# A change to a kernel

A Trainium2 kernel in Tile. Each change is traced through the code before it is run; then its result is given, and at the end why.

## The inputs

From the reference program:

~~~python
kernel_name = 'mk_conv_attn_hybrid_d4_conv_nhwc96_1f976d'
~~~

The reference program's inputs, by name, type and shape:

~~~text
x: float32 [4, 64, 64, 96]
L0_conv_in_proj_w: float32 [384, 96]
L0_conv_conv_w: float32 [192, 1, 3, 3]
L0_conv_conv_b: float32 [192]
L0_conv_x_proj_weight: float32 [4, 38, 192]
L0_conv_dt_projs_weight: float32 [4, 192, 6]
L0_conv_dt_projs_bias: float32 [4, 192]
L0_conv_A_logs: float32 [768, 16]
L0_conv_Ds: float32 [768]
L0_conv_out_norm_w: float32 [192]
L0_conv_out_norm_b: float32 [192]
L0_conv_out_proj_w: float32 [96, 192]
L1_conv_in_proj_w: float32 [768, 192]
L1_conv_conv_w: float32 [384, 1, 3, 3]
L1_conv_conv_b: float32 [384]
L1_conv_x_proj_w: float32 [4, 44, 384]
L1_conv_dt_w: float32 [4, 384, 12]
L1_conv_dt_b: float32 [4, 384]
L1_conv_A_logs: float32 [1536, 16]
L1_conv_Ds: float32 [1536]
L1_conv_out_norm_w: float32 [384]
L1_conv_out_norm_b: float32 [384]
L1_conv_out_proj_w: float32 [192, 384]
L2_attn_Wqkv: float32 [96, 288]
L2_attn_bqkv: float32 [288]
L2_attn_Wff: float32 [96, 96]
L2_attn_bff: float32 [96]
L2_ffn_W1: float32 [384, 96]
L2_ffn_b1: float32 [384]
L2_ffn_W2: float32 [96, 384]
L2_ffn_b2: float32 [96]
L3_attn_Wqkv: float32 [96, 288]
L3_attn_bqkv: float32 [288]
L3_attn_Wff: float32 [96, 96]
L3_attn_bff: float32 [96]
L3_ffn_W1: float32 [384, 96]
L3_ffn_b1: float32 [384]
L3_ffn_W2: float32 [96, 384]
L3_ffn_b2: float32 [96]
~~~

## The kernel

This version passes the check below. Parts that the changes do not touch are left out, as marked.

~~~python
from contextlib import ExitStack
import concourse.bass as bass
import concourse.tile as tile
from concourse import mybir
F32 = mybir.dt.float32
F16 = mybir.dt.float16
F8 = mybir.dt.float8e5
AF = mybir.ActivationFunctionType
ALU = mybir.AluOpType
AX = mybir.AxisListType
PSUM = bass.MemoryType.PSUM
DRAM = bass.MemoryType.DRAM
ET = mybir.EngineType
IN_ORDER = {ET.PE, ET.DVE, ET.Activation, ET.Pool}
NB, HH, WW, CH = 4, 64, 64, 96
LTOK = HH * WW
WF = WW // 2 + 1
NST = 16
C, P = 3, 128
SM = 512
LATE, BURST = "late", "burst"
RATES = [0.67, 1.37, 2.22, 1.62, 1.62, 1.62]
EXP_LN = "natural_log_exp_and_others"
class Cfg:
    def __init__(self, pre, NI, KI, NR, nat, R, parts, rows, segs, eps):
        self.pre = pre
        self.NI, self.PI, self.KI = NI, P // NI, KI
        self.DI = C * self.PI
        self.NR, self.L, self.nat = NR, NR * 64, nat
        self.R, self.M = R, R + 2 * NST
        self.parts = parts
        self.rows = [(sum(rows[:i]), n) for i, n in enumerate(rows)]
        self.segs = [(sum(segs[:i]), n) for i, n in enumerate(segs)]
        self.eps = eps
CFG0 = Cfg("l0", 2, 1, HH, 0, 6, [(0, 32), (32, 64)], [8] * 8, [512] * 8, 1e-5)
CFG1 = Cfg("l1", 1, 2, WF, 1, 12, [(0, WF)], [8, 8, 6, 6, 5], [512, 512, 384, 384, 320], 1e-5)
def spread(flat, n, inner):
    return flat.rearrange("p (r i) -> p i r", i=inner)
class Env:
    def __init__(self, tc, psum):
        self.tc, self.nc, self.psum = tc, tc.nc, psum
        self.later, self.task, self.wants = [], None, None
    def defer(self, fn):
        self.later.append(fn)
    def pool(self, name):
        return self.tc.tile_pool(name=name, bufs=1, reuse_waits="tile")
    def start(self, task):
        self.finish()
        self.task, self.wants = task, None
    def step(self, kind):
        later, self.later = self.later, []
        for fn in later:
            fn()
        if self.task is None or self.wants not in (None, kind):
            return False
        try:
            self.wants = next(self.task)
        except StopIteration:
            assert not self.later
            self.task = None
        return True
    def finish(self):
        while self.task is not None:
            self.step(self.wants)
class Block:
    def __init__(self, tc, pool, cfg, w, ident, dram):
        self.tc, self.nc, self.cfg, self.dram, self.w = tc, tc.nc, cfg, dram, w
        self.ident = ident
        nc = tc.nc
        def load(name, shape, src=None):
            t = pool.tile(list(shape), F32, name=f"{cfg.pre}_{name}", tag=f"{cfg.pre}{name}")
            nc.sync.dma_start(out=t, in_=w[name] if src is None else src)
            return t
        self.xpw = load("xpw", (P, C, 4, cfg.NI * cfg.M))
        self.dtw = load("dtw", (cfg.NI * cfg.M, 4, C * P))
        self.dtb = load("dtb", (P, C, 4))
        self.conv_b = load("conv_b", (P, C))
        self.lnw = load("lnw", (P, C))
        self.lnb = load("lnb", (P, C))
        self.mean_w = load("mean_w", (P, P))
        self.A = load("alog", (P, C, 4, NST))
        nc.scalar.activation(self.A, self.A, AF.Exp)
        nc.vector.tensor_scalar(self.A, self.A, -1.0, None, ALU.mult)
        self.eps = pool.tile([P, 1], F32, name=cfg.pre + "_eps", tag=cfg.pre + "eps")
        nc.vector.memset(self.eps, cfg.eps)
        self.skip = pool.tile([P, C, P], F32, name=cfg.pre + "_skip", tag=cfg.pre + "skip")
        self.diag = dram.tile([P, C, 9, P], F32, name=cfg.pre + "_diagd", tag=cfg.pre + "diagd")
        with tc.tile_pool(name=cfg.pre + "ini", bufs=1) as ip:
            ds = ip.tile([P, C, 4], F32, name=cfg.pre + "_ds", tag="ds")
            nc.sync.dma_start(out=ds, in_=w["ds"])
            dsum = ip.tile([P, C], F32, name=cfg.pre + "_dsum", tag="dsum")
            nc.vector.tensor_reduce(dsum, ds, AX.X, ALU.add)
            convw = ip.tile([P, C, 9], F32, name=cfg.pre + "_convw", tag="convw")
            nc.sync.dma_start(out=convw, in_=w["conv_w"])
            for c in range(C):
                nc.vector.tensor_scalar(self.skip[:, c, :], ident, dsum[:, c : c + 1], None, ALU.mult)
                diag = ip.tile([P, 9, P], F32, name=f"{cfg.pre}_diag{c}", tag="diag", bufs=2)
                for t in range(9):
                    nc.vector.tensor_scalar(diag[:, t, :], ident, convw[:, c, t : t + 1], None, ALU.mult)
                nc.sync.dma_start(out=self.diag[:, c], in_=diag)
    def dram_tile(self, name, shape, g, bufs=2):
        pre = self.cfg.pre
        return self.dram.tile(list(shape), F32, name=f"{pre}_{name}_{g}", tag=f"{pre}{name}", bufs=bufs)
    def in_proj(self, out, wi, half, xin, n):
        cfg = self.cfg
        for i in range(cfg.NI):
            for ki in range(cfg.KI):
                self.nc.tensor.matmul(
                    out[i * cfg.PI : (i + 1) * cfg.PI, :n],
                    wi[:, ki, half, :],
                    xin[:, max(i, ki), :n],
                    start=(ki == 0),
                    stop=(ki == cfg.KI - 1),
                )
    def project(self, E, g, xf, out):
        nc, tc, cfg = self.nc, self.tc, self.cfg
        L, NR = cfg.L, cfg.NR
        u = [self.dram_tile(f"u{j}", (P, C, L), g) for j in range(2)]
        gz = self.dram_tile("gz", (P, C, L), g)
        out.update(u=u, gz=gz)
        PR = max(b - a for a, b in cfg.parts)
        with E.pool(f"{cfg.pre}pj{g}") as sp:
            for c in range(C):
                diag = sp.tile([P, 9, P], F32, name=f"{cfg.pre}_dg_{g}_{c}", tag="diag")
                nc.sync.dma_start(out=diag, in_=self.diag[:, c])
                wi = sp.tile([CH, cfg.KI, 2, cfg.PI], F32, name=f"{cfg.pre}_wi_{g}_{c}", tag="wi", bufs=2)
                nc.sync.dma_start(out=wi, in_=self.w["inw"][:, :, :, c, :])
                for p0, p1 in cfg.parts:
                    nm = f"{cfg.pre}_{g}_{c}_{p0}"
                    pr = p1 - p0
                    def load(r, n, what):
                        x = sp.tile([CH, 2, 512], F32, name=f"xi{what}_{nm}_{r}", tag="xin", bufs=2)
                        nc.sync.dma_start(out=x[:, :, : n * 64], in_=xf[:, :, r * 64 : (r + n) * 64])
                        return x
                    def visits(blocks, half, done):
                        nxt = load(*blocks[0], half)
                        for b, (r, n) in enumerate(blocks):
                            x, nxt = nxt, load(*blocks[b + 1], half) if b + 1 < len(blocks) else None
                            pi = E.psum(f"pi{half}_{nm}_{r}")
                            self.in_proj(pi, wi, half, x, n * 64)
                            E.defer(lambda r=r, n=n, pi=pi: done(r, n, pi))
                            yield
                    pad = sp.tile([P, PR + 2, 66], F32, name=f"pad_{nm}", tag="pad")
                    nc.gpsimd.memset(pad[:, : pr + 2, 0:1], 0.0)
                    nc.gpsimd.memset(pad[:, : pr + 2, 65:66], 0.0)
                    if p0 == 0:
                        nc.gpsimd.memset(pad[:, 0, :], 0.0)
                    if p1 == NR:
                        nc.gpsimd.memset(pad[:, pr + 1, :], 0.0)
                    def to_pad(r, n, pi):
                        nc.scalar.copy(
                            pad[:, r - p0 + 1 : r - p0 + 1 + n, 1:65],
                            pi[:, : n * 64].rearrange("p (r w) -> p r w", w=64),
                        )
                    lo, hi = max(p0 - 1, 0), min(p1 + 1, NR)
                    blocks = [(r, min(8, hi - r)) for r in range(lo, hi, 8)]
                    if blocks[-1][1] < 4 and len(blocks) > 1:
                        cut = hi - lo
                        k = len(blocks)
# ... lines 160 to 162 left out
                    uh = sp.tile([P, PR * 64], F32, name=f"uh_{nm}", tag="h", bufs=2)
                    def to_u(r, n, pc):
                        nc.scalar.activation(
                            uh[:, (r - p0) * 64 : (r - p0 + n) * 64], pc[:, : n * 64], AF.Identity,
                            bias=self.conv_b[:, c : c + 1],
                        )
# ... lines 169 to 190 left out
                    ut = sp.tile([P, 64, PR], F32, name=f"ut_{nm}", tag="h", bufs=2)
                    for w in range(0, 64, 8):
                        yield LATE
                        nc.gpsimd.tensor_copy(
                            ut[:, w : w + 8, :pr],
                            uh[:, : pr * 64].rearrange("p (r w) -> p w r", w=64)[:, w : w + 8, :],
# ... lines 197 to 201 left out
                    zh = sp.tile([P, PR * 64], F32, name=f"zh_{nm}", tag="h", bufs=2)
                    def to_z(r, n, pz):
                        nc.scalar.copy(zh[:, (r - p0) * 64 : (r - p0 + n) * 64], pz[:, : n * 64])
                    yield from visits([(r, n) for r, n in cfg.rows if p0 <= r < p1], 1, to_z)
                    yield BURST
# ... lines 207 to 210 left out
    def gated(self, E, g, io, out_proj):
# ... lines 212 to 214 left out
        with E.pool(f"{cfg.pre}nm{g}") as sp:
            wo = sp.tile([P, C, self.w["wo"].shape[2]], F32, name=f"{cfg.pre}_wo_{g}", tag="wo")
            nc.sync.dma_start(out=wo, in_=self.w["wo"])
            tiles = [
                (b, i, r + i, min(2, n - i)) for b, (r, n) in enumerate(cfg.rows) for i in range(0, n, 2)
            ]
            def load(b, i, r, n):
                nm = f"{cfg.pre}_{g}_{r}"
                yt = sp.tile([P, 2, 2, C * P], F32, name=f"yt_{nm}", tag="yt", bufs=2)
                nc.sync.dma_start(
                    out=yt[: n * 64, 0], in_=yn[:, r * 64 : (r + n) * 64, :].rearrange("k t c -> t k c")
                )
                for m in range(n):
                    nc.sync.dma_start(out=yt[m * 64 : (m + 1) * 64, 1], in_=yo[r + m])
                ut = sp.tile([P, C, P], F32, name=f"ut_{nm}", tag="ut", bufs=2)
                nc.sync.dma_start(out=ut[:, :, : n * 64], in_=u[:, :, r * 64 : (r + n) * 64])
                return yt, ut
# ... lines 232 to 234 left out
            for b, (r, nr) in enumerate(cfg.rows):
                n = nr * 64
                nm = f"{cfg.pre}_{g}_{r}"
                z = sp.tile([P, C, 512], F32, name=f"zb_{nm}", tag="zb")
                nc.sync.dma_start(out=z[:, :, :n], in_=gz[:, :, r * 64 : r * 64 + n])
                y = sp.tile([P, C, 512], F32, name=f"yb_{nm}", tag="yb")
                for i in range(0, nr, 2):
                    m = min(2, nr - i) * 64
                    yt, ut = nxt
                    more = next(todo, None)
                    nxt = load(*more) if more else None
                    ps = E.psum(f"py_{nm}_{i}")[:, : C * P].rearrange("p (c t) -> p c t", c=C)
                    for c in range(C):
# ... lines 248 to 251 left out
                    for c in range(C):
                        for k in range(4):
                            nc.tensor.matmul(
# ... lines 255 to 257 left out
                                start=False,
                                stop=(c == C - 1 and k == 3),
                                is_transpose=True,
                            )
                        if c < C - 1:
                            yield
                    E.defer(lambda i=i, m=m, ps=ps, y=y: nc.scalar.copy(y[:, :, i * 64 : i * 64 + m], ps[:, :, :m]))
                    yield
                pm = E.psum(f"pm_{nm}")
# ... lines 267 to 273 left out
                sq = sp.tile([P, C, 512], F32, name=f"sq_{nm}", tag="sq")
# ... lines 275 to 281 left out
                ln = sp.tile([P, 512], F32, name=f"ln_{nm}", tag="ln")
# ... lines 283 to 296 left out
class Phase:
    def __init__(self, blk, g, io, side, rate):
        self.blk, self.g, self.io, self.side, self.rate = blk, g, io, side, rate
class Seg:
    def __init__(self, ph, k, a, S, first, last):
        self.ph, self.blk, self.cfg = ph, ph.blk, ph.blk.cfg
        self.k, self.a, self.S, self.first, self.last = k, a, S, first, last
        self.rev = k >= 2
        self.nm = f"{self.cfg.pre}_{ph.g}_{k}_{a}"
        self.blocks = [(t, min(P, S - t)) for t in range(0, S, P)]
        full = S // P
        self.runs = [(0, full, P)] + ([(full, full + 1, S % P)] if S % P else [])
        self.bx, self.b, self.c = {}, {}, {}
class Step:
    def __init__(self, z, q, c):
        self.z, self.q, self.c = z, q, c
        self.nm = f"{z.nm}_{q}_{c}"
def scans(tc, ctx, phases, ident):
    nc = tc.nc
    NBK = SM // P
    NQ = NST // 4
    sp = ctx.enter_context(tc.tile_pool(name="scan", bufs=1))
    ps = ctx.enter_context(tc.tile_pool(name="scanps", bufs=1, space=PSUM))
    E = Env(tc, lambda name: ps.tile([P, 512], F32, name=name, tag="ms"))
    segs = []
    for ph in phases:
        for k in (0, 2, 1, 3):
            order = ph.blk.cfg.segs[::-1] if k >= 2 else ph.blk.cfg.segs
            segs += [Seg(ph, k, a, S, i == 0, i == len(order) - 1) for i, (a, S) in enumerate(order)]
    def prepare(z):
        blk, cfg, k, S, nm = z.blk, z.cfg, z.k, z.S, z.nm
        rows = cfg.NI * cfg.M
        def room():
            return ps.tile([P, 512], F32, name=f"pp_{nm}", tag="pp")
        z.u = u = sp.tile([P, C, SM], F32, name=f"us_{nm}", tag="us")
        nc.sync.dma_start(out=u[:, :, :S], in_=z.ph.io["u"][k % 2][:, :, z.a : z.a + S])
        z.xd = blk.dram_tile("xd", (rows, SM), nm, bufs=4)
        yield
        yield
        px = room()
        for c in range(C):
            nc.tensor.matmul(px[:rows, :S], blk.xpw[:, c, k, :], u[:, c, :S], start=(c == 0), stop=(c == C - 1))
        yield
        xs = sp.tile([P, SM], F32, name=f"xs_{nm}", tag="xs", bufs=2)
        nc.scalar.copy(xs[:rows, :S], px[:rows, :S])
        nc.sync.dma_start(out=z.xd[:, :S], in_=xs[:rows, :S])
        yield
        z.delta = sp.tile([P, C, SM], F32, name=f"delta_{nm}", tag="delta", bufs=2)
        for c in range(C):
            pd = room()
            nc.tensor.matmul(pd[:, :S], blk.dtw[:, k, c * P : (c + 1) * P], xs[:rows, :S], start=True, stop=True)
            yield
            nc.scalar.activation(z.delta[:, c, :S], pd[:, :S], AF.Identity, bias=blk.dtb[:, c, k : k + 1])
        yield BURST
        nc.scalar.activation(z.delta[:, :, :S], z.delta[:, :, :S], AF.Softplus)
        nc.scalar.preload_act_table_set(EXP_LN)
        yield
        pb = room()
        pbv = pb[:, : NBK * rows].rearrange("p (b m) -> p b m", b=NBK)
        for i, (t, n) in enumerate(z.blocks):
            nc.tensor.transpose(pbv[:n, i, :], xs[:rows, t : t + n], ident[:rows, :rows])
        z.bt = sp.tile([P, NBK, rows], F32, name=f"bt_{nm}", tag=f"bt{cfg.pre}", bufs=2)
        yield
        for lo, hi, n in z.runs:
            nc.scalar.copy(z.bt[:n, lo:hi, :], pbv[:n, lo:hi, :])
        yield
        yield
        z.du = sp.tile([P, C, SM], F32, name=f"du_{nm}", tag="du", bufs=2)
        nc.vector.tensor_tensor(z.du[:, :, :S], z.delta[:, :, :S], u[:, :, :S], ALU.mult)
        yield
        z.dut = sp.tile([P, NBK, C, P], F32, name=f"dut_{nm}", tag="dut", bufs=2)
        for c in range(C):
            pt = room().rearrange("p (b d) -> p b d", b=NBK)
            for i, (t, n) in enumerate(z.blocks):
                nc.tensor.transpose(pt[:n, i, :], z.du[:, c, t : t + n], ident)
            yield
            for lo, hi, n in z.runs:
                nc.scalar.copy(z.dut[:n, lo:hi, c], pt[:n, lo:hi, :])
    def broadcast(z, n, what):
        cfg, S = z.cfg, z.S
        NI, PI = cfg.NI, cfg.PI
        t = sp.tile([P, 2, SM], F32, name=f"bc{what}_{z.nm}_{n}", tag=f"bc{what}", bufs=2 + 2 * what)
        for i in range(NI):
            r = i * cfg.M + cfg.R + what * NST + n
            nc.sync.dma_start(
                out=t[i * PI : (i + 1) * PI, :, :S],
                in_=z.xd[r : r + 2, :S].rearrange("(o n) l -> o n l", o=1).to_broadcast([PI, 2, S]),
            )
        return t
    def fetch(z, q):
        z.c[q] = [broadcast(z, 4 * q + 2 * j, 1) for j in range(2)]
        z.b[q] = broadcast(z, 4 * q + 2, 0)
    def make_bx(z, q):
        NI, PI, M, R = z.cfg.NI, z.cfg.PI, z.cfg.M, z.cfg.R
        for j in range(2):
            t = sp.tile([P, NBK, C, P], F32, name=f"bx_{z.nm}_{q}_{j}", tag="bx", bufs=4)
            z.bx[q, j] = t
            for b, (_, n) in enumerate(z.blocks):
                for i in range(NI):
                    m = i * M + R + 4 * q + j
                    ch = slice(i * PI, (i + 1) * PI)
                    nc.scalar.activation(
                        t[:n, b, :, ch], z.dut[:n, b, :, ch], AF.Copy, scale=z.bt[:n, b, m : m + 1]
                    )
                    yield
    def take(gen, n):
        for _ in range(n):
            next(gen, None)
    def drain(gen):
        for _ in gen:
            pass
    def room(st, j):
        return ps.tile([P, 512], F32, name=f"ab_{st.nm}_{j}", tag="ab", bufs=3)
    def transposed(st, j):
        pb = room(st, j)
        for b, (t, n) in enumerate(st.z.blocks):
            nc.tensor.transpose(pb[:, t : t + n], st.z.bx[st.q, j][:n, b, st.c], ident[:n, :n])
        return pb
    def exp(out, st, n):
        z = st.z
        nc.scalar.activation(
            out, z.delta[:, st.c, : z.S], AF.Exp, scale=z.blk.A[:, st.c, z.k, n : n + 1]
        )
    def front_x(st):
        st.ax = sp.tile([P, 2, SM], F32, name=f"ax_{st.nm}", tag="ax", bufs=2)
        for j in range(2):
            exp(st.ax[:, j, : st.z.S], st, 4 * st.q + j)
    def front_y(st, j):
        st.ay[j] = room(st, 2 + j)
        exp(st.ay[j][:, : st.z.S], st, 4 * st.q + 2 + j)
    def front_b(st):
        S = st.z.S
        st.hy = sp.tile([P, 2, SM], F32, name=f"hy_{st.nm}", tag="hy")
        du = st.z.du[:, st.c : st.c + 1, :S].to_broadcast([P, 2, S])
        nc.gpsimd.tensor_tensor(st.hy[:, :, :S], du, st.z.b[st.q][:, :, :S], ALU.mult)
    def scan(st, h, j, a, b, n):
        z = st.z
        step = -1 if z.rev else 1
        nc.vector.tensor_tensor_scan(
            h[:, j, : z.S][:, ::step],
            a[:, : z.S][:, ::step],
            b[:, : z.S][:, ::step],
            0.0 if z.first else z.state[st.c][:, n : n + 1],
            ALU.mult,
            ALU.add,
        )
    def keep_state(st, h, n0):
        z = st.z
        if not z.last:
            e = 0 if z.rev else z.S - 1
            nc.scalar.copy(
                z.state[st.c][:, n0 : n0 + 2].rearrange("p (j o) -> p j o", o=1), h[:, :, e : e + 1]
            )
    def accumulate(st, hc, n0):
        z = st.z
        for j in range(2):
            blocks = list(enumerate(z.blocks))
            for b, (t, n) in blocks[:: 1 - 2 * j]:
                nc.tensor.matmul(
                    z.acc[st.c][:n, b, :],
                    hc[:, j, t : t + n],
                    ident,
                    start=(n0 + j == 0 and b == 0),
                    stop=(n0 + j == NST - 1 and b == 0),
                    is_transpose=True,
                )
    def open_segment(z, before):
        if z.first:
            z.state = [
                sp.tile([P, NST], F32, name=f"state_{z.nm}_{c}", tag=f"state{c}", bufs=2) for c in range(C)
            ]
        else:
            z.state = before.state
        z.acc = [
            ps.tile([P, 512], F32, name=f"acc_{z.nm}_{c}", tag=f"acc{c}").rearrange("p (b d) -> p b d", b=NBK)
            for c in range(C)
        ]
    def close_chunk(st):
        z, c = st.z, st.c
        y = sp.tile([P, NBK, P], F32, name=f"y_{st.nm}", tag="y", bufs=2)
        for lo, hi, n in z.runs:
            nc.scalar.copy(y[:n, lo:hi], z.acc[c][:n, lo:hi])
            t = z.a + lo * P
            nc.sync.dma_start(
                out=z.ph.io["y"][z.k % 2][z.k // 2, t : t + (hi - lo) * n, c * P : (c + 1) * P].rearrange(
                    "(b p) d -> p b d", p=n
                ),
                in_=y[:n, lo:hi],
            )
    steps = [Step(z, q, c) for z in segs for q in range(NQ) for c in range(C)]
    none = iter(())
    with tc.manual_schedule(engines=IN_ORDER):
        drain(prepare(segs[0]))
        drain(make_bx(segs[0], 0))
        fetch(segs[0], 0)
        st = steps[0]
        st.px, st.ay = [transposed(st, j) for j in range(2)], {}
        front_x(st)
        front_b(st)
        front_y(st, 0)
        bgen, pgen, pwants, at, due = none, none, None, 0, 0.0
        def prepare_more(kind):
            nonlocal pwants
            if pwants not in (None, kind):
                return False
            pwants = next(pgen, LATE)
            return True
        def slot(kind):
            nonlocal due
            prepare_more(None)
            due = min(due + st.z.ph.rate / 2, 2.0)
            ran = True
            while ran and due >= 1.0:
                ran = E.step(kind)
                due -= ran
        def burst():
            if pwants is BURST:
                return prepare_more(BURST)
            if E.wants is BURST:
                E.step(BURST)
                return True
            return False
        for i, st in enumerate(steps):
            z, q, c, S = st.z, st.q, st.c, st.z.S
            nxt = steps[i + 1] if i + 1 < len(steps) else None
            if q == 0 and c == 0:
                after = segs[at + 1] if at + 1 < len(segs) else None
                if at == 0 or z.ph is not segs[at - 1].ph:
                    z.ph.io["y"] = [z.blk.dram_tile(f"y{j}", (2, z.cfg.L, C * P), z.ph.g) for j in range(2)]
                    E.start(z.ph.side(E))
                open_segment(z, segs[at - 1] if at else None)
                if after and after.ph is not z.ph:
                    E.finish()
                pgen, pwants = prepare(after) if after else none, None
                at += 1
            if c == 0:
                if q + 1 < NQ:
                    bgen = make_bx(z, q + 1)
                    fetch(z, q + 1)
                elif after:
                    drain(pgen)
                    bgen = make_bx(after, 0)
                    fetch(after, 0)
            per = -(-2 * z.cfg.NI * NBK // C)
            hx = sp.tile([P, 2, SM], F32, name=f"hx_{st.nm}", tag="hx")
            scan(st, hx, 0, st.ax[:, 0], st.px[0], 4 * q)
            front_y(st, 1)
            if nxt:
                nxt.ay = {}
                front_x(nxt)
            long = burst()
            scan(st, hx, 1, st.ax[:, 1], st.px[1], 4 * q + 1)
            keep_state(st, hx, 4 * q)
            if nxt:
                if c == C - 1:
                    drain(bgen)
                nxt.px = [transposed(nxt, 0)]
            hcx = sp.tile([P, 2, SM], F32, name=f"hcx_{st.nm}", tag="hcx")
            nc.gpsimd.tensor_tensor(hcx[:, :, :S], hx[:, :, :S], z.c[q][0][:, :, :S], ALU.mult)
            first = 0 if long else per - per // 2
            take(bgen, first)
            scan(st, st.hy, 0, st.ay[0], st.hy[:, 0], 4 * q + 2)
            if nxt:
                nxt.px.append(transposed(nxt, 1))
            slot(None)
            scan(st, st.hy, 1, st.ay[1], st.hy[:, 1], 4 * q + 3)
            keep_state(st, st.hy, 4 * q + 2)
            if nxt:
                front_y(nxt, 0)
            take(bgen, per - first)
            accumulate(st, hcx, 4 * q)
            slot(LATE)
            hcy = sp.tile([P, 2, SM], F32, name=f"hcy_{st.nm}", tag="hcy")
            nc.vector.tensor_tensor(hcy[:, :, :S], st.hy[:, :, :S], z.c[q][1][:, :, :S], ALU.mult)
            if nxt:
                front_b(nxt)
            accumulate(st, hcy, 4 * q + 2)
            if q == NQ - 1:
                close_chunk(st)
        E.finish()
def normalized(E, ins, grp, eps, g, images, out, dram):
    nc = E.nc
    xn = dram.tile([CH, len(images), LTOK], F32, name=f"xn_{g}", tag="xn", bufs=2)
    out["xf"] = xn
    with E.pool(f"gn{g}") as sp:
        for i, b in enumerate(images):
            st = sp.tile([CH, 8, 6], F32, name=f"gst_{b}", tag="gst", bufs=2)
            for q in range(8):
                x = sp.tile([CH, 512], F32, name=f"gx_{b}_{q}", tag="gx", bufs=3)
                nc.sync.dma_start(out=x, in_=ins["xT"][b, :, q * 512 : (q + 1) * 512])
                yield
                nc.vector.bn_stats(st[:, q, :], x)
            mv = sp.tile([CH, 2], F32, name=f"gmv_{b}", tag="gmv", bufs=2)
            nc.vector.bn_aggr(mv, st.rearrange("p a b -> p (a b)"))
            yield
            pg = E.psum(f"pg_{b}")
            nc.tensor.matmul(pg[:CH, 0:1], grp, mv[:, 0:1], start=True, stop=True)
            yield
            gm = sp.tile([CH, 2], F32, name=f"gm_{b}", tag="gm", bufs=2)
            nc.vector.tensor_copy(gm[:, 0:1], pg[:CH, 0:1])
            dv = sp.tile([CH, 1], F32, name=f"gdv_{b}", tag="gdv", bufs=2)
            nc.vector.tensor_tensor(dv, mv[:, 0:1], gm[:, 0:1], ALU.subtract)
            nc.vector.scalar_tensor_tensor(dv, dv, dv, mv[:, 1:2], ALU.mult, ALU.add)
            yield
            pv = E.psum(f"pgv_{b}")
            nc.tensor.matmul(pv[:CH, 0:1], grp, dv, start=True, stop=True)
            yield
            nc.scalar.activation(gm[:, 1:2], pv[:CH, 0:1], AF.Ln, bias=eps[:CH])
            nc.scalar.activation(gm[:, 1:2], gm[:, 1:2], AF.Exp, scale=-0.5)
            yield
            for q in range(8):
                x = sp.tile([CH, 512], F32, name=f"gy_{b}_{q}", tag="gx", bufs=3)
                nc.sync.dma_start(out=x, in_=ins["xT"][b, :, q * 512 : (q + 1) * 512])
                yield LATE
                nc.vector.tensor_scalar(x, x, gm[:, 0:1], gm[:, 1:2], ALU.subtract, ALU.mult)
                nc.sync.dma_start(out=xn[:, i, q * 512 : (q + 1) * 512], in_=x)
        yield
def out0(images, ins, x0):
    def task(E, blk, sp, wo, y, r, nr):
        nc = E.nc
        PI = blk.cfg.PI
        tok = slice(r * 64, (r + nr) * 64)
        for i, b in enumerate(images):
            xr = sp.tile([P, 4, CH], F32, name=f"xr_{b}_{r}", tag="xr", bufs=2)
            nc.sync.dma_start(out=xr, in_=ins["x"][b, tok, :].rearrange("(t p) c -> p t c", p=P))
            po = E.psum(f"po_{b}_{r}")[:, : 4 * CH].rearrange("p (t c) -> p t c", t=4)
            half = slice(i * PI, (i + 1) * PI)
            for m in range(4):
                for c in range(C):
                    nc.tensor.matmul(
                        po[:, m, :],
                        y[half, c, m * P : (m + 1) * P],
                        wo[half, c, :],
                        start=(c == 0),
                        stop=(c == C - 1),
                    )
            yield
            nc.vector.tensor_tensor(xr, xr, po, ALU.add)
            nc.sync.dma_start(out=x0[b][tok, :].rearrange("(t p) c -> p t c", p=P), in_=xr)
    return task
def out1(att, b):
    def task(E, blk, sp, wo, y, r, nr):
        nc = E.nc
        a = sp.tile([HH, 8, 2 * CH], F32, name=f"ab_{b}_{r}", tag="ab")
        for i0 in range(0, nr, 2):
            m = min(2, nr - i0)
            po = E.psum(f"po1_{b}_{r}_{i0}")[:HH, : 4 * CH].rearrange("p (k c) -> p k c", k=2)
            for i in range(m):
                for c in range(C):
                    nc.tensor.matmul(
                        po[:, i, :],
                        y[:, c, (i0 + i) * HH : (i0 + i + 1) * HH],
                        wo[:, c, :],
                        start=(c == 0),
                        stop=(c == C - 1),
                    )
            E.defer(lambda i0=i0, m=m, po=po: nc.scalar.copy(a[:, i0 : i0 + m, :], po[:, :m, :]))
            yield
        nc.sync.dma_start(out=att[:, r : r + nr, :], in_=a[:, :nr, :])
    return task
def fourier(E, cst, x, b, dram, out):
    nc = E.nc
    xf = dram.tile([CH, 2, WF * HH], F32, name=f"xf_{b}", tag="xf", bufs=2)
    out["xf"] = xf
    G = 12
    with E.pool(f"ff{b}") as sp:
        fw = sp.tile([WW, 2 * WF], F32, name=f"fw_{b}", tag="fw")
        nc.sync.dma_start(out=fw, in_=cst["fw"])
        fh = sp.tile([HH, 2, 2 * HH], F32, name=f"fh_{b}", tag="fh")
        nc.sync.dma_start(out=fh, in_=cst["fh"])
        z = sp.tile([HH, 2 * WF, CH], F32, name=f"z_{b}", tag="z")
        def load(c0):
            t = sp.tile([WW, HH, G], F32, name=f"xw_{b}_{c0}", tag="xw", bufs=2)
            nc.sync.dma_start(out=t, in_=x.rearrange("(h w) c -> w h c", w=WW)[:, :, c0 : c0 + G])
            return t
        nxt = load(0)
        yield
        yield
        for c0 in range(0, CH, G):
            xw, nxt = nxt, load(c0 + G) if c0 + G < CH else None
            for i0 in range(0, G, 6):
                pz = E.psum(f"pfz_{b}_{c0}_{i0}")[:HH, : 12 * WF].rearrange("p (c k) -> p c k", c=6)
                for i in range(6):
                    nc.tensor.matmul(pz[:, i, :], xw[:, :, i0 + i], fw, start=True, stop=True)
                c1 = c0 + i0
                E.defer(
                    lambda c1=c1, pz=pz: nc.scalar.copy(z[:, :, c1 : c1 + 6], pz.rearrange("p c k -> p k c"))
                )
                yield
        for k0 in range(0, WF, 4):
            nk = min(4, WF - k0)
            px = E.psum(f"pfx_{b}_{k0}").rearrange("p (k r h) -> p k r h", k=4, r=2)
            for i in range(nk):
                o = px[:CH, i, :, :].rearrange("p r h -> p (r h)")
                nc.tensor.matmul(o, z[:, k0 + i, :], fh[:, 0, :], start=True, stop=False)
                nc.tensor.matmul(o, z[:, WF + k0 + i, :], fh[:, 1, :], start=False, stop=True)
            def put(k0=k0, nk=nk, px=px):
                xo = sp.tile([CH, 2, 4, HH], F32, name=f"xo_{b}_{k0}", tag="xo", bufs=2)
                nc.scalar.copy(xo[:, :, :nk, :], px[:CH, :nk].rearrange("p k r h -> p r k h"))
                nc.sync.dma_start(
                    out=xf[:, :, k0 * HH : (k0 + nk) * HH], in_=xo[:, :, :nk, :].rearrange("p r k h -> p r (k h)")
                )
# ... lines 699 to 701 left out
def inverse(E, cst, att, x, b, x1):
    nc = E.nc
    G = 32
    with E.pool(f"fi{b}") as sp:
        ih = sp.tile([HH, 2, 2 * HH], F32, name=f"ih_{b}", tag="ih")
        nc.sync.dma_start(out=ih, in_=cst["ih"])
        iw = sp.tile([WF, 2, WW], F32, name=f"iw_{b}", tag="iw")
        nc.sync.dma_start(out=iw, in_=cst["iw"])
        for c0 in range(0, CH, G):
            a = sp.tile([HH, WF, 2, G], F32, name=f"at_{b}_{c0}", tag="at")
# ... lines 712 to 715 left out
            v = sp.tile([WF, G, 2, HH], F32, name=f"v_{b}_{c0}", tag="v")
            for i0 in range(0, G, 4):
                pv = E.psum(f"piv_{b}_{c0}_{i0}").rearrange("p (c r h) -> p c r h", c=4, r=2)
                for i in range(4):
                    o = pv[:WF, i, :, :].rearrange("p r h -> p (r h)")
                    nc.tensor.matmul(o, a[:, :, 0, i0 + i], ih[:, 0, :], start=True, stop=False)
                    nc.tensor.matmul(o, a[:, :, 1, i0 + i], ih[:, 1, :], start=False, stop=True)
                E.defer(lambda i0=i0, pv=pv, v=v: nc.scalar.copy(v[:, i0 : i0 + 4], pv[:WF]))
                yield
            HC = 16
            for h0 in range(0, HH, HC):
                xr = sp.tile([WW, HC, G], F32, name=f"xr1_{b}_{c0}_{h0}", tag="xr", bufs=2)
# ... lines 728 to 742 left out
NT = LTOK // P
def tokens(E, ins, consts, ident, x1, b, out):
    nc = E.nc
    A = CH + 1
    with E.pool(f"tk{b}") as sp:
        eps = sp.tile([P, 1], F32, name=f"tk_eps_{b}", tag="eps")
        nc.vector.memset(eps, 1e-5)
        mask = sp.tile([CH, CH], F32, name=f"tk_mask_{b}", tag="mask")
        nc.sync.dma_start(out=mask, in_=consts["head_mask"])
        x = sp.tile([P, NT, CH], F32, name=f"tok_{b}", tag="tok")
        nc.sync.dma_start(out=x, in_=x1.rearrange("(p t) c -> p t c", t=NT))
        xn = sp.tile([P, NT, A], F32, name=f"xn_{b}", tag="xn")
        nc.gpsimd.memset(xn[:, :, CH:A], 1.0)
        yield
        yield
        def layer_norm(nm):
            Q = 8
            parts = []
            def scale(part, ts):
                t0, v = part
                for t in ts:
                    nc.scalar.activation(xn[:, t0 + t, :CH], xn[:, t0 + t, :CH], AF.Copy, scale=v[:, t : t + 1])
            n = NT // Q
            for i in range(n + 2):
# ... lines 767 to 769 left out
                if i < n:
                    t0 = i * Q
                    s = sp.tile([P, 2, Q], F32, name=f"lns_{nm}_{t0}", tag="lns", bufs=3)
# ... lines 773 to 785 left out
                if i < n:
                    sq = sp.tile([P, Q, CH], F32, name=f"lnq_{nm}_{t0}", tag="lnq", bufs=2)
# ... lines 788 to 793 left out
        def small(rows, lhs, rhs, name, into):
            pw = E.psum(name)[:rows, : rhs.shape[1]]
            nc.tensor.matmul(pw, lhs, rhs, start=True, stop=True)
            E.defer(lambda: into(pw))
        for ly in (2, 3):
            nm = f"{b}_{ly}"
            wq = sp.tile([A, 3 * CH], F32, name=f"wqkv_{nm}", tag="wqkv")
            nc.sync.dma_start(out=wq, in_=ins[f"l{ly}_wqkv"])
            wqt = sp.tile([CH, A], F32, name=f"wqt_{nm}", tag="wqt")
            nc.sync.dma_start(out=wqt, in_=ins[f"l{ly}_wqt"])
            wff = sp.tile([CH, CH], F32, name=f"wff_{nm}", tag="wff")
            nc.sync.dma_start(out=wff, in_=ins[f"l{ly}_wff"])
            bff = sp.tile([A, CH], F32, name=f"bff_{nm}", tag="bff")
            nc.sync.dma_start(out=bff, in_=ins[f"l{ly}_bff"])
            q = {}
            for name, shape in (("w1", [CH, 4 * CH]), ("w2", [P, 3, CH]), ("b1", [P, 3]), ("b2", [P, CH])):
                t = sp.tile(shape, F32, name=f"{name}_{nm}", tag=name)
                src = ins[f"l{ly}_{name}"]
                nc.sync.dma_start(out=t, in_=src.to_broadcast([P, CH]) if name == "b2" else src)
                q[name] = sp.tile(shape, F8, name=f"q{name}_{nm}", tag=f"q{name}")
                yield LATE
# ... lines 815 to 824 left out
            gs = sp.tile([A, A], F32, name=f"gs_{nm}", tag="gs")
            nc.scalar.copy(gs, pg)
            yield
            gv = sp.tile([A, CH], F32, name=f"gv_{nm}", tag="gv")
            small(A, gs, wq[:, 2 * CH : 3 * CH], f"pgv_{nm}", lambda t: nc.scalar.copy(gv, t))
            yield
            mt = sp.tile([CH, CH], F32, name=f"mt_{nm}", tag="mt")
            small(CH, gv, wq[:, CH : 2 * CH], f"pm_{nm}", lambda t: nc.vector.tensor_tensor(mt, t, mask, ALU.mult))
            yield
            pw = sp.tile([CH, CH], F32, name=f"pws_{nm}", tag="pws")
            small(CH, mt, wff, f"pw_{nm}", lambda t: nc.scalar.copy(pw, t))
            yield
            wo = sp.tile([A, CH], F32, name=f"wo_{nm}", tag="wo")
            small(A, wqt, pw, f"pe_{nm}", lambda t: nc.vector.tensor_tensor(wo, t, bff, ALU.add))
            yield
            for g in range(NT // 4):
# ... lines 841 to 843 left out
                xt = sp.tile([A, 512], F32, name=f"xt_{nm}_{g}", tag="xt", bufs=2)
                E.defer(lambda xt=xt, pt=pt: nc.scalar.copy(xt, pt))
                yield
                po = E.psum(f"pao_{nm}_{g}")[:, : 4 * CH].rearrange("p (t c) -> p t c", t=4)
                for i in range(4):
                    nc.tensor.matmul(po[:, i, :], xt[:, i * P : (i + 1) * P], wo, start=True, stop=True)
                xs = x[:, g * 4 : g * 4 + 4, :]
                E.defer(lambda xs=xs, po=po: nc.vector.tensor_tensor(xs, xs, po, ALU.add))
                yield
            yield from layer_norm(nm + "f")
            for g in range(NT // 4):
# ... lines 855 to 857 left out
                x8 = sp.tile([CH, 512], F8, name=f"x8_{nm}_{g}", tag="x8", bufs=2)
                E.defer(lambda x8=x8, pt=pt: nc.vector.tensor_copy(x8, pt, saturate=False))
                yield
                h16 = sp.tile([P, 3, 512], F16, name=f"h16_{nm}_{g}", tag="h16")
                h8 = sp.tile([P, 3, 512], F8, name=f"h8_{nm}_{g}", tag="h8")
                for j in range(3):
                    ph = E.psum(f"ph_{nm}_{g}_{j}")
                    nc.tensor.matmul(ph, q["w1"][:, j * P : (j + 1) * P], x8, start=True, stop=True)
                    E.defer(lambda j=j, ph=ph, h16=h16: nc.scalar.copy(h16[:, j, :], ph))
                    yield LATE if j == 2 else None
                for j in range(3):
                    nc.vector.tensor_scalar(
# ... lines 870 to 883 left out
                y16 = sp.tile([P, 4, CH], F16, name=f"y16_{nm}_{g}", tag="y16")
                E.defer(lambda y16=y16, po=po: nc.scalar.copy(y16, po))
                yield LATE
                nc.vector.tensor_tensor(
# ... lines 888 to 893 left out
def build(tc, ins, consts, out):
    nc = tc.nc
    with ExitStack() as ctx:
        cp = ctx.enter_context(tc.tile_pool(name="const", bufs=1))
        dram = ctx.enter_context(tc.tile_pool(name="dram", bufs=1, space=DRAM))
        nc.scalar.preload_act_table_set(EXP_LN)
        ident = cp.tile([P, P], F32, name="ident", tag="ident")
        nc.sync.dma_start(out=ident, in_=consts["ident"])
        grp = cp.tile([CH, CH], F32, name="grp", tag="grp")
# ... lines 903 to 907 left out
        x0 = [dram.tile([LTOK, CH], F32, name=f"x0_{b}", tag=f"x0_{b}") for b in range(NB)]
        x1 = [dram.tile([LTOK, CH], F32, name=f"x1_{b}", tag=f"x1_{b}") for b in range(NB)]
        pairs = [dict(images=range(2 * g, 2 * g + 2)) for g in range(2)]
        single = [dict() for _ in range(NB)]
        def begin0(E, g):
            io = pairs[g]
            yield from normalized(E, ins, grp, blk[0].eps, g, io["images"], io, dram)
            yield from blk[0].project(E, g, io["xf"], io)
        def end0(E, g):
            io = pairs[g]
            put = out0(io["images"], ins, x0)
            yield from blk[0].gated(
                E, g, io, lambda E, *a: put(E, blk[0], *a)
            )
            yield
        def begin1(E, b):
            io = single[b]
            yield from fourier(E, consts, x0[b], b, dram, io)
            yield from blk[1].project(E, b, io["xf"], io)
        def end1(E, b):
            io = single[b]
            att = dram.tile([HH, WF, 2 * CH], F32, name=f"att_{b}", tag="att", bufs=2)
            put = out1(att, b)
            yield from blk[1].gated(
                E, b, io, lambda E, *a: put(E, blk[1], *a)
            )
            yield
            yield from inverse(E, consts, att, x0[b], b, x1[b])
            yield from tokens(E, ins, consts, ident, x1[b], b, out)
        def side(*parts):
            def run(E):
                for fn, i in parts:
                    yield from fn(E, i)
            return run
        def alone(task):
            with tc.tile_pool(name="aloneps", bufs=4, space=PSUM) as ps:
                E = Env(tc, lambda name: ps.tile([P, 512], F32, name=name, tag="ps"))
                E.start(task(E))
                E.finish()
        alone(side((begin0, 0)))
        with ExitStack() as inner:
            scans(
                tc,
                inner,
                [
                    Phase(blk[0], 0, pairs[0], side((begin0, 1)), RATES[0]),
                    Phase(blk[0], 1, pairs[1], side((end0, 0), (begin1, 0), (begin1, 1)), RATES[1]),
                    Phase(blk[1], 0, single[0], side((end0, 1), (begin1, 2), (begin1, 3)), RATES[2]),
                    Phase(blk[1], 1, single[1], side((end1, 0)), RATES[3]),
                    Phase(blk[1], 2, single[2], side((end1, 1)), RATES[4]),
                    Phase(blk[1], 3, single[3], side((end1, 2)), RATES[5]),
                ],
                ident,
# ... lines 961 to 982 left out
def _block_inputs(np, cfg, g):
    NI, PI, M, R = cfg.NI, cfg.PI, cfg.M, cfg.R
    def chan(v):
        v = v.reshape((C, PI) + v.shape[1:])
        v = v.transpose((1, 0) + tuple(range(2, v.ndim)))
        return np.concatenate([v] * NI)
    def dirs(v):
        v = v.reshape((4, cfg.DI) + v.shape[1:])
        return chan(v.transpose((1, 0) + tuple(range(2, v.ndim))))
# ... lines 992 to 1020 left out
def kernel(**inputs):
# ... lines 1022 to 1048 left out
    for into, group in ((ins, data), (consts, _constants(np))):
        for name, v in group.items():
            v = np.ascontiguousarray(v)
            arrays[f"in_{name}"] = v
            into[name] = nc.dram_tensor(
                f"in_{name}", v.shape, mybir.dt.from_np(v.dtype), kind="ExternalInput"
            ).ap()
    out = nc.dram_tensor("out_0", (NB, LTOK, CH), F32, kind="ExternalOutput").ap()
# ... lines 1057 to 1061 left out
~~~

## The check

Each version is built for the chip and then run in the instruction-level simulator with its race detector on. The run must end, and the outputs must be finite and agree with the reference within bounds. A version can fail by a data race, a semaphore race, a deadlock, NaN or inf, wrong values, a read of memory that it has not written, or a refusal by the build. The simulator fills memory that was never written with NaN and refuses most reads of bytes that still belong to an earlier tile. Tile gives a tile its slot at its first write; tiles of one tag take their slots in the order in which the code first writes them, while other ready work may be reordered; a deadlock over slots is found when the kernel is built.

## Change 1, to the kernel above

~~~diff
--- before.py
+++ after.py
@@ -19,7 +19,7 @@
 C, P = 3, 128
 SM = 512
 LATE, BURST = "late", "burst"
-RATES = [0.67, 1.37, 2.22, 1.62, 1.62, 1.62]
+RATES = [0.67, 1.37, 2.4, 1.64, 1.64, 1.64]
 EXP_LN = "natural_log_exp_and_others"
 class Cfg:
     def __init__(self, pre, NI, KI, NR, nat, R, parts, rows, segs, eps):
@@ -444,7 +444,7 @@
         z = st.z
         if not z.last:
             e = 0 if z.rev else z.S - 1
-            nc.scalar.copy(
+            nc.gpsimd.tensor_copy(
                 z.state[st.c][:, n0 : n0 + 2].rearrange("p (j o) -> p j o", o=1), h[:, :, e : e + 1]
             )
     def accumulate(st, hc, n0):
@@ -494,6 +494,7 @@
         front_x(st)
         front_b(st)
         front_y(st, 0)
+        closing = None
         bgen, pgen, pwants, at, due = none, none, None, 0, 0.0
         def prepare_more(kind):
             nonlocal pwants
@@ -503,12 +504,9 @@
             return True
         def slot(kind):
             nonlocal due
-            prepare_more(None)
-            due = min(due + st.z.ph.rate / 2, 2.0)
-            ran = True
-            while ran and due >= 1.0:
-                ran = E.step(kind)
-                due -= ran
+            due = min(due + st.z.ph.rate / 3, 3.0)
+            if due >= 1.0:
+                due -= E.step(kind)
         def burst():
             if pwants is BURST:
                 return prepare_more(BURST)
@@ -522,6 +520,9 @@
             if q == 0 and c == 0:
                 after = segs[at + 1] if at + 1 < len(segs) else None
                 if at == 0 or z.ph is not segs[at - 1].ph:
+                    if closing:
+                        close_chunk(closing)
+                        closing = None
                     z.ph.io["y"] = [z.blk.dram_tile(f"y{j}", (2, z.cfg.L, C * P), z.ph.g) for j in range(2)]
                     E.start(z.ph.side(E))
                 open_segment(z, segs[at - 1] if at else None)
@@ -546,33 +547,38 @@
                 front_x(nxt)
             long = burst()
             scan(st, hx, 1, st.ax[:, 1], st.px[1], 4 * q + 1)
-            keep_state(st, hx, 4 * q)
+            slot(None)
             if nxt:
                 if c == C - 1:
                     drain(bgen)
                 nxt.px = [transposed(nxt, 0)]
             hcx = sp.tile([P, 2, SM], F32, name=f"hcx_{st.nm}", tag="hcx")
             nc.gpsimd.tensor_tensor(hcx[:, :, :S], hx[:, :, :S], z.c[q][0][:, :, :S], ALU.mult)
+            keep_state(st, hx, 4 * q)
             first = 0 if long else per - per // 2
             take(bgen, first)
             scan(st, st.hy, 0, st.ay[0], st.hy[:, 0], 4 * q + 2)
             if nxt:
                 nxt.px.append(transposed(nxt, 1))
+            prepare_more(None)
             slot(None)
             scan(st, st.hy, 1, st.ay[1], st.hy[:, 1], 4 * q + 3)
             keep_state(st, st.hy, 4 * q + 2)
             if nxt:
                 front_y(nxt, 0)
             take(bgen, per - first)
+            if closing:
+                close_chunk(closing)
             accumulate(st, hcx, 4 * q)
+            prepare_more(None)
             slot(LATE)
             hcy = sp.tile([P, 2, SM], F32, name=f"hcy_{st.nm}", tag="hcy")
             nc.vector.tensor_tensor(hcy[:, :, :S], st.hy[:, :, :S], z.c[q][1][:, :, :S], ALU.mult)
             if nxt:
                 front_b(nxt)
             accumulate(st, hcy, 4 * q + 2)
-            if q == NQ - 1:
-                close_chunk(st)
+            closing = st if q == NQ - 1 else None
+        close_chunk(closing)
         E.finish()
 def normalized(E, ins, grp, eps, g, images, out, dram):
     nc = E.nc
~~~

### Trace

1. The diff, in order.
 - `RATES`: entries 2 to 5 change; no buffer.
 - `keep_state`: the copy into `z.state[st.c][:, n0 : n0 + 2]` moves from the Scalar engine to GpSimd; tags `state{c}`, `hx`, `hy`.
 - `closing = None`: Python state for a delayed `close_chunk`.
 - `slot`: no longer calls `prepare_more`; adds rate/3 with cap 3.0; makes at most one `E.step`.
 - Phase change: closes a pending chunk before the new `y` DRAM tiles and `E.start`.
 - Step body: a third `slot(None)` after the second `hx` scan; `keep_state(st, hx, ...)` after `hcx`; two explicit `prepare_more(None)`; `close_chunk(closing)` before `accumulate(st, hcx, 4 * q)`; `closing` set at the end of the step; a last `close_chunk(closing)` after the loop. Tags `acc{c}`, `y`, `ms`, `pp`.

2. `RATES` and `slot`. The largest rise per slot is 2.4/3 = 0.8, so one `E.step` per slot suffices on average. For rate 0.67, `due` runs 0.22, 0.45, 0.67, 0.89, 1.12, then a step runs. Does a refused step lose work? `E.step` returns False and `due -= False` leaves the balance; `E.finish()` drains whatever remains. Deferred functions are run at the head of every `E.step`, refused or not. The rates therefore alter placement, not what is computed.

3. `keep_state` on GpSimd, legality. Destination and source are both [P, 2, 1] fp32 views; `state` and `hx`/`hy` come from `sp`, an SBUF pool. The Trainium skill (PSUM page) states that GpSimd cannot touch PSUM; no operand here is in PSUM. The engine's `tensor_copy` is already used on `ut`. The operand question is settled by the tile definitions.

4. `keep_state`, values and order. Step q=0, c=0 of a first segment: the two scans use initial 0.0 and write `hx[:, 0]` and `hx[:, 1]`; then `hcx` reads `hx`; then the copy writes columns 0 and 1 at e = S-1 (or e = 0 when reversed). In the next segment the scan on column n reads `z.state[st.c][:, n : n + 1]`, written twelve steps earlier. Could the delayed copy overwrite column n0+1 before the second scan reads it? That scan is traced before the copy, so a tracked WAR dependency holds the copy. A last segment writes nothing and has no successor reading it; the next direction allocates new states.

5. Pool neighbours. The Pool order is now `hcx`, keep `hx`, keep `hy`, `front_b(nxt)`, with side-task work between. The Trainium skill (GPSIMD page) warns that consecutive Pool instructions are no barrier between cores reading each other's partitions. Both the copy and its neighbours stay on their own partitions, and `hx` comes from DVE, so the RAW wait is cross-engine and made by Tile. Does `hx` (one slot) get rewritten early? The next step's first `hx` scan needs a release that includes this copy, and the copy precedes it in the code. For `hy`, `front_b(nxt)` writes a new tile after keep `hy` and `hcy` have been traced. No later instruction is needed to free either slot.

6. Delayed close, first trips. Step q=3, c=0 ends with `closing` = that step. In q=3, c=1, `close_chunk` copies `acc[0]` before `accumulate` into `acc[1]`. Then c=2 closes `acc[1]`. Each `acc` is [P, 512] fp32 = 2048 bytes, one bank; the tags are ms 1, pp 1, ab 3, acc0 to acc2: eight banks. The copy and the next accumulation are on different banks, and the copy depends on the final transposes into its own bank.

7. Segment boundary. At the next q=0, c=0, `open_segment` calls `ps.tile` for all three `acc` tags while old `acc2` is still unread. Does the new `acc2` take the bank? A slot is given at first write, and new `acc[2]` is first written at q=0, c=2. The pending close is traced in q=0, c=0, before `accumulate(st, hcx, 4 * q)`. `close_chunk` uses `st.z.acc`, where `st` is the saved step, so it reads the old object. New `acc[0]` was released by a close two steps earlier. The old data survive until copied.

8. Phase boundary. The side task of phase 1 (`end0` on pair 0) reads the `y` written in phase 0. Is its last chunk stored in time? `close_chunk(closing)` runs before `E.start(z.ph.side(E))`, so the store is traced before any reader. It addresses `z.ph.io["y"]` through the old segment's phase, so the new tiles do not redirect it. `closing = None` then prevents a second copy. At `at == 0` it is None.

9. The end. The last step has q = 3, so `closing` is a Step; the final call stores its chunk before `E.finish()`. Nothing is dropped: every q=3 step is closed exactly once, by the next step, a phase change, or this call.

10. The moved `prepare_more` calls. Before, each of two slots called it once, ahead of its `E.step`; now the two explicit calls stand at the same two places. The new slot calls none. A segment's prepare sequence therefore advances as before, and `drain(pgen)` at q=3, c=0 still completes it. Single-slot `pp` still sees its reader traced before the next write.

11. The new `slot(None)` and slot deadlock. Side matmuls enter PE before `transposed(nxt, 0)`. `ms` has one slot: can a new `ms` tile wait on a reader behind it? `E.step` runs all deferred readers before `next(self.task)`, and readers not deferred follow their `yield` inside the same task, ahead of its next allocation in the printed tasks. The `ab` sequence (`front_y(st, 1)`, two transposes, `front_y(nxt, 0)`) keeps its order against the scans: `transposed(nxt, 0)` still follows the second `hx` scan. `burst()` followed at once by this slot is just two successive generator steps. Parts of `project` and `gated` are left out; their `yield` protocol is not altered by an extra call site.

12. ACT order for the delayed close. The copy waits for the previous step's `accumulate(st, hcy, ...)` on PE, which waits on DVE `hcy` of that step. All of these are traced earlier; `y` has two slots, and its store is issued in the same function. No cycle forms, and no SBUF tile is added.

13. Weighing. No step yields a fault. The riskiest access is the read of old `acc2` after `open_segment` has named its successor; `if closing: close_chunk(closing)` ahead of the first accumulation, with the successor first written two steps later, closes it. The handover of `y` at a phase change is next, closed by the call before `E.start`. The forecast is that the version passes, with residual doubt over scheduling in the unseen lines.

Verdict before the run: it passes the check (chance of passing: 88 in 100).

### Result

The version passed the check. It also gave the right result on a Trainium2 chip.

## Why change 1 passed

A near version produced NaN or inf:

~~~text
NonfiniteError: l0_y1_0_1200 has 1024 nan elements, 2.083333333333333%
~~~

From that version to this one:

~~~diff
--- before.py
+++ after.py
@@ -20,5 +20,5 @@
 SM = 512
 LATE, BURST = "late", "burst"
-RATES = [0.67, 1.37, 2.22, 1.62, 1.62, 1.62]
+RATES = [0.67, 1.37, 2.4, 1.64, 1.64, 1.64]
 EXP_LN = "natural_log_exp_and_others"
 class Cfg:
@@ -521,4 +521,7 @@
                 after = segs[at + 1] if at + 1 < len(segs) else None
                 if at == 0 or z.ph is not segs[at - 1].ph:
+                    if closing:
+                        close_chunk(closing)
+                        closing = None
                     z.ph.io["y"] = [z.blk.dram_tile(f"y{j}", (2, z.cfg.L, C * P), z.ph.g) for j in range(2)]
                     E.start(z.ph.side(E))
~~~

The rule comes from the code: Tile orders accesses as they are traced, so a DRAM read traced before its producing store gets no wait on it. The weak place is the phase change. The chunk left pending there is c = 2 of the reversed k = 3 segment at a = 0. `if closing: close_chunk(closing)` stores it before `E.start(z.ph.side(E))` installs the task that reads `y`.

The near version lacks that line. While phase 0's side task is absent, `due` rises to its cap of 3.0, because a refused step subtracts nothing. In phase 1's first step, `slot(None)` can therefore advance `end0` ahead of the ordinary `close_chunk(closing)`.

The message fits. 1024 / 0.0208333 = 49152 = 2 × 64 × 384, one `yo[r + m]` load. The missing chunk covers 512 transposed tokens, so 8 of that row's 64, over 128 channels in one direction: 8 × 128 = 1024. `l0_y1_0` names phase 0's tile. The exact load is likely, since lines of `gated` are left out.

The `RATES` hunk does not touch entries 0 and 1, which govern this handover. The original kernel closed the chunk inside its own step, before any `E.start`. Later phase changes without the line: not run.

The trace in hindsight. Step 8 decided it: it asked whether the side task could read phase 0's `y` before the last chunk is stored, and closed that with the call ahead of `E.start`. Step 13 ranked this second, behind the `acc2` read; the near run shows the handover is a real failure.

Step 11 has a false phrase: "`burst()` followed at once by this slot is just two successive generator steps". The second `hx` scan stands between them, `burst()` may advance `pgen` rather than the side task, and the slot may take no step. Its conclusion is unaffected.

The recounts hold: eight PSUM banks, twelve steps per segment, `acc[0]` closed two steps before reuse. Step 11 also rested partly on left-out lines of `project` and `gated`; the pass settles that doubt for this build.

To carry over. When a store is delayed into a later loop step, check at every phase change that it is traced before any newly started task can read its DRAM tile, counting slots that may run earlier in that step and the credit carried into them.
